# A change to a kernel

A Trainium2 kernel in raw Bass. Each change is traced through the code before it is run; then its result is given, and at the end why.

## The inputs

From the reference program:

~~~python
kernel_name = 'mk_perceiver_d2_seqx_r8_75a08e'
~~~

The reference program's inputs, by name, type and shape:

~~~text
x: float32 [8, 32, 256]
ctx_2048: float32 [8, 512, 256]
mask_BxS2_bk0: bool [8, 512]
L0_xattn_ln_w: float32 [256]
L0_xattn_ln_b: float32 [256]
L0_xattn_wq: float32 [2048, 256]
L0_xattn_wq_scale: float32 []
L0_xattn_q_in_scale: float32 [256]
L0_xattn_wqx: float32 [2048, 256]
L0_xattn_wqx_scale: float32 []
L0_xattn_qx_in_scale: float32 [256]
L0_xattn_wk: float32 [1024, 256]
L0_xattn_wk_scale: float32 []
L0_xattn_k_in_scale: float32 [256]
L0_xattn_wv: float32 [1024, 256]
L0_xattn_wv_scale: float32 []
L0_xattn_v_in_scale: float32 [256]
L0_xattn_w_kv_x: float32 [2048, 256]
L0_xattn_qln_w: float32 [128]
L0_xattn_qln_b: float32 [128]
L0_xattn_kln_w: float32 [128]
L0_xattn_kln_b: float32 [128]
L0_xattn_qxln_w: float32 [128]
L0_xattn_qxln_b: float32 [128]
L0_xattn_kxln_w: float32 [128]
L0_xattn_kxln_b: float32 [128]
L0_xattn_wproj: float32 [256, 4096]
L0_xattn_proj_w_scale: float32 []
L0_xattn_proj_in_scale: float32 []
L0_xattn_proj_smooth: float32 [4096]
L0_attn_Wxproj: float32 [129, 256]
L0_attn_Winproj: float32 [64, 256]
L0_attn_Woutproj: float32 [256, 64]
L0_attn_conv_w: float32 [256, 1, 4]
L0_attn_conv_b: float32 [256]
L0_attn_A_log: float32 [64]
L0_attn_D: float32 [256]
L0_ffn_Wr: float32 [256, 8]
L0_ffn_Wg: float32 [8, 256, 256]
L0_ffn_Wu: float32 [8, 256, 256]
L0_ffn_Wd: float32 [8, 256, 256]
L1_attn_Wq: float32 [256, 256]
L1_attn_Wk: float32 [256, 64]
L1_attn_Wv: float32 [256, 64]
L1_attn_Wo: float32 [256, 256]
L1_ffn_lut: float32 [16]
L1_ffn_gate_idx: int32 [688, 256]
L1_ffn_up_idx: int32 [688, 256]
L1_ffn_down_idx: int32 [256, 688]
~~~

## The kernel

This version passes the check below. Parts that the changes do not touch are left out, as marked.

~~~python
from contextlib import ExitStack
import concourse.bass as bass
from concourse import mybir
fp32 = mybir.dt.float32
fp32r = mybir.dt.float32r
bf16 = mybir.dt.bfloat16
u16 = mybir.dt.uint16
u8 = mybir.dt.uint8
i32 = mybir.dt.int32
ALU = mybir.AluOpType
ACT = mybir.ActivationFunctionType
AX = mybir.AxisListType.X
DS = bass.DynSlice
B, S, C, NK = 8, 32, 256, 512
T = B * S
TT, CT, KT = T // 128, C // 128, NK // 128
G, HPG, D = 8, 2, 128
NH = G * HPG
NCH = 6
VARIANT = [0, 0, 1, 3, 3, 2]
SCALED = [0, 1, 3, 2]
EPS = 1e-5
SSM = 64
NE = 8
INTER, IPAD = 688, 768
IT = IPAD // 128
# ... lines 27 to 33 stand in the diff
                  ("kln_b", 1), ("qxln_w", 1), ("qxln_b", 1), ("kxln_w", 1), ("kxln_b", 1), ("smooth", 2 * NH),
                  ("conv_w", 4 * CT), ("conv_b", CT), ("ssm_d", CT), ("w_scale", 4), ("proj_w_scale", 1),
                  ("proj_in_scale", 1), ("lut", LUTN), ("a_log", 1)]:
    COL[_name] = slice(_n, _n + _w)
    _n += _w
NVEC = _n
CONST, _n = {}, 0
for _name, _w in [("ident", 128), ("ones", 128), ("center", 128), ("mixed", S), ("cos", S), ("sin", S), ("iota", LUTN)]:
    CONST[_name] = slice(_n, _n + _w)
    _n += _w
NCONST = _n
FRONT, LOOP, LAST, TAIL, LATE = range(5)
WORDS = [
    ("consts", NCONST, FRONT, LATE), ("vec", NVEC, FRONT, LATE), ("small", 960, FRONT, LATE),
# ... lines 48 to 51 left out
    ("sq", 512, FRONT, LAST), ("qfront", 1024, FRONT, LAST),
# ... lines 53 to 55 left out
    ("raw", 2 * TT * 1024, FRONT, FRONT), ("xs", 4 * CT * T, FRONT, FRONT), ("lnT", CT * T, FRONT, FRONT),
    ("kT", G * T, FRONT, FRONT), ("v", TT * 1024, FRONT, FRONT), ("attn", 4 * 512, FRONT, FRONT),
    ("s", 2 * KT * NK, LOOP, LAST, "wch"), ("catx", NH * T, LOOP, LAST, "zu"),
    ("px", CT * NH * 64, LOOP, LAST, "catc"), ("qtmp", 1280, LOOP, LAST, "catc"),
    ("vecs", 5 * NK, LOOP, LAST, "raw"), ("ctx_hi1", CT * NK, LOOP, LAST, "raw"),
    ("keys", B * KT * C, TAIL, LATE, "catc"),
    ("lutw", NLUT, LOOP, LATE, "xs"), ("luttmp", 3 * CT * IPAD, LOOP, LATE),
# ... lines 63 to 65 left out
    ("hpad", CT * B * (S + 3), TAIL, TAIL),
# ... lines 67 to 69 left out
    ("rotact", 4 * 1024, LATE, LATE), ("probs", 2 * TT * NK, LATE, LATE),
]
def place():
# ... lines 73 to 83 left out
    return at, max(p + w for p, w, _, _ in done)
# ... lines 85 to 97 left out
def build(nc, io, out):
    ctx = ExitStack()
    with ctx:
        at, words = place()
        size = {name: w for name, w, *_ in WORDS}
        size["A"], at["A"] = size["A_first"] + size["A_last"], at["A_first"]
        def tensor(name, dtype):
            with ExitStack() as stack:
                if at[name]:
                    stack.enter_context(nc.sbuf_tensor(f"below_{name}_{dtype}", [128, at[name]], fp32))
                return stack.enter_context(nc.sbuf_tensor(f"{name}_{dtype}", [128, size[name]], dtype))
        tensors = {(name, fp32): tensor(name, fp32) for name in size}
        for name in ("wkc", "wkT", "ctx_hi0", "ctx_hi1", "ctxT_ring", "A_hi", "A", "catx", "A_first", "beta", "gu_a", "gu_b", "gu_hi", "hT_hi",
# ... lines 111 to 113 left out
        def sem(name):
            return ctx.enter_context(nc.semaphore(name))
        def buf(name, *dims, skip=0, dtype=fp32):
            n = 1
            for d in dims:
                n *= d
            wide = {fp32: 1, fp32r: 1, i32: 1, bf16: 2, u8: 4}[dtype]
            v = tensors[name, dtype if dtype == fp32r else fp32][:, skip:skip + -(-n // wide)]
            if dtype not in (fp32, fp32r):
                v = v.bitcast(dtype)
            if len(dims) == 2:
                return v.rearrange("p (a b) -> p a b", a=dims[0])
            if len(dims) == 3:
                return v.rearrange("p (a b c) -> p a b c", a=dims[0], b=dims[1])
            return v
        def bank(n, *dims):
            v = PS[:, n * 512:(n + 1) * 512]
            if len(dims) == 2:
                return v[:, 0:dims[0] * dims[1]].rearrange("p (a b) -> p a b", a=dims[0])
            if len(dims) == 3:
                return v[:, 0:dims[0] * dims[1] * dims[2]].rearrange("p (a b c) -> p a b c", a=dims[0], b=dims[1])
            return v
        consts, vec = buf("consts", NCONST), buf("vec", NVEC)
        def const(name):
            return consts[:, CONST[name]]
        def col(name, i=0):
            return vec[:, COL[name].start + i:COL[name].start + i + 1]
        ident, ones = const("ident"), const("ones")
        _at = [0]
        def small(*dims):
# ... lines 144 to 146 left out
            v = buf("small", *dims, skip=_at[0])
# ... lines 148 to 169 left out
        h, hT = buf("h", TT, C), buf("hT", CT, T)
        ld_const, ld_x, ld_wkn, ld_wkT, ld_wvT = (sem(n) for n in ("ld_const", "ld_x", "ld_wkn", "ld_wkT", "ld_wvT"))
        ld_chunk = [sem("ld_chunk0"), sem("ld_chunk1")]
        ld_wpc, ld_wpx = sem("ld_wpc"), sem("ld_wpx")
        ld_idx = [sem("ld_idx0"), sem("ld_idx1"), sem("ld_idx2")]
# ... lines 175 to 180 stand in the diff
        wpx_hi_ready, wpx_split = sem("wpx_hi_ready"), sem("wpx_split")
        wk_hi_ready, wk_split = sem("wk_hi_ready"), sem("wk_split")
        ctx_hi_ready, ctx_split, A_hi_ready, A_split = (sem(n) for n in ("ctx_hi_ready", "ctx_split", "A_hi_ready",
                                                                         "A_split"))
        z_act, deviations, y_core = (sem(n) for n in ("z_act", "deviations", "y_core"))
        xs_ready, wk_centered, bk_ready = sem("xs_ready"), sem("wk_centered"), sem("bk_ready")
        proj_full, proj_read = sem("proj_full"), sem("proj_read")
        z_ready = sem("z_ready")
        ring_full = sem("ring_full")
        ring_read = {"act": sem("ring_read_act"), "dve": sem("ring_read_dve")}
        shifted_core, exp_core, weights_core = (sem(n) for n in ("shifted_core", "exp_core", "weights_core"))
        core_full, core_added = sem("core_full"), sem("core_added")
        eps_ready, loop_over = sem("eps_ready"), sem("loop_over")
        ld_ctxT, ld_ctx = [sem("ld_ctxT0"), sem("ld_ctxT1")], [sem("ld_ctx0"), sem("ld_ctx1")]
        kx_full, sq_ready, krstd_ready, krs_ready, beta_turned = (sem(n) for n in ("kx_full", "sq_ready", "krstd_ready",
                                                                                   "krs_ready", "beta_turned"))
        st_full, scaled, sum_read, mxf_ready, tr_full, m_ready, mb_full = (sem(n) for n in (
            "st_full", "scaled", "sum_read", "mxf_ready", "tr_full", "m_ready", "mb_full"))
        shifted, p_ready, psum_ready, sum_full, r_ready, pctx, px_ready = (sem(n) for n in (
            "shifted", "p_ready", "psum_ready", "sum_full", "r_ready", "pctx", "px_ready"))
        v_full, v_read, catx_ready, proj_out = (sem(n) for n in ("v_full", "v_read", "catx_ready", "proj_out"))
        idx_ready, bits_ready, lut_leaf, lut_term = (sem(n) for n in ("idx_ready", "bits_ready", "lut_leaf", "lut_term"))
        lut_added = [sem("lut_added0"), sem("lut_added1"), sem("lut_added2")]
        def chunk_reads(n, q):
            return 4 * (n - (n > 2)) + q + 1
        class Steps:
# ... lines 207 to 215 left out
            def over(self, turns):
                assert self.k == self.per, self.k
                self.base, self.k = self.start + turns * self.per, 0
# ... lines 219 to 233 left out
        def act_rstd(act, step, n, k, src=None, scale=1.0):
            act.wait_ge(ln_var, k + 1)
            step(nc.scalar.activation(rs0[:, 0:n], mv[:, 0:n, 1] if src is None else src, ACT.Ln, scale=scale, bias=eps))
            nc.scalar.activation(rs0[:, 0:n], rs0[:, 0:n], ACT.Exp, scale=-0.5).then_inc(ln_rstd, 1)
        y_bf = buf("qfront", 1024, dtype=bf16)
# ... lines 239 to 251 stand in the diff
        wch = [buf("wch", CT, 1024), buf("wch", CT, 1024, skip=2048)]
        wpc = buf("zu", NH, C)
        raw = [buf("raw", TT, 1024), buf("raw", TT, 1024, skip=2048)]
        RAW_SLOT = {0: 0, 1: 1, 2: 0, 3: 1, 4: 0}
        lnT, xs = buf("lnT", CT, T), buf("xs", 4, CT, T)
        zlnT, kT, v = buf("zu", 8, T), buf("kT", G, T), buf("v", TT, 1024)
        zq = [zlnT, buf("xs", 8, T)]
        at_s = [buf("attn", 16, 32, skip=1024 * n) for n in range(2)]
        at_p = [buf("attn", 16, 32, skip=1024 * n + 512) for n in range(2)]
        y_all = [buf("wch", 8, T, skip=2048 + 1024 * n, dtype=bf16) for n in range(2)]
# ... lines 262 to 264 left out
        A = buf("A", B, CT, NH * S)
        beta = buf("beta", 4, T)
        ctxT = [buf("ctxT_ring", CT, NK), buf("ctxT_ring", CT, NK, skip=CT * NK)]
        keysr = [buf("ctx_ring", KT, C), buf("ctx_ring", KT, C, skip=KT * C)]
        sS = [buf("s", KT, NK), buf("s", KT, NK, skip=KT * NK)]
        sq = buf("sq", 1024, dtype=bf16)
        mx, nm, R = buf("vecs", 512), buf("vecs", 512, skip=512), buf("vecs", 512, skip=1024)
        ps2 = buf("vecs", 2, 512, skip=1536)
        px = buf("px", CT, NH, 64)
        catx = buf("catx", NH, T, dtype=fp32r)
# ... lines 275 to 284 left out
        ctx_lo = [buf("ctxT_ring", CT, NK, skip=k * CT * NK, dtype=fp32r) for k in range(2)]
        A_hi = buf("A_hi", CT, NK, dtype=fp32r)
        A_lo = buf("A", B, CT, NH * S, dtype=fp32r)
# ... lines 288 to 290 left out
        busy = consts[:, 0:256].bitcast(bf16)
        def keep_clock(n, nb):
            for _ in range(n):
                nc.tensor.matmul(bank(nb), busy[:, 0:128], busy, start=True, stop=True)
        def loop_pe(pe, turn, mix_core, scores_core):
            def step(b, k, pair=None, prev=True, more=True, late_pair=None):
                scores(b, k)
                if prev:
                    mix(b - 1, 1 - k, 0)
                maxima(b)
                if prev:
                    mix(b - 1, 1 - k, 1)
                    total(b - 1)
                spread(b)
                if pair is not None:
                    values(pair, 0)
                    values(pair, 1)
                if late_pair is not None:
                    keys(b + 1, 1 - k, range(2))
                    values(late_pair, 0)
                    values(late_pair, 1)
                    keys(b + 1, 1 - k, range(2, KT))
                elif more:
                    keys(b + 1, 1 - k)
# ... lines 315 to 336 left out
            def keys(b, k, tiles=range(KT)):
                pe.wait_ge(ctx_split, b + 1)
                for t in tiles:
                    n = 4 * b + t
                    for hf in range(2):
                        if not (isinstance(b, int) and n == 0):
                            pe.wait_ge(sq_ready, 2 * n + hf - 1)
                        last = product(bank(hf), k, t, wk_hi[:, :, hf * 512:hf * 512 + 512],
                                       wk_lo[:, :, hf * 512:hf * 512 + 512])
# ... lines 346 to 360 left out
            def spread(b):
                pe.wait_ge(m_ready, b + 1)
                for j in range(4):
                    last = nc.tensor.transpose(bank(4, 4, 128)[:, j, :], mshift[:, j:j + 1].broadcast_to([128, 128]), ident)
# ... lines 365 to 379 left out
            def project_core(parts):
# ... lines 381 to 383 left out
                for part in parts:
                    pe.wait_ge(catc_ready, part + 1)
# ... lines 386 to 391 left out
            def project_out(j, heads, after):
                pe.wait_ge(catx_ready, after)
                for i in heads:
                    if j == 0 and i % 4 == 0:
                        pe.wait_ge(wpx_split, i // 4 + 1)
                    cat = catx[:, i, j * 128:j * 128 + 128]
# ... lines 398 to 401 left out
            def values(p, hf):
                if hf == 0:
# ... lines 404 to 407 left out
                for g in range(4 * hf, 4 * hf + 4):
                    for c in range(CT):
                        last = nc.tensor.matmul(bank(3 if hf else 7)[:, (g % 4) * 128:(g % 4 + 1) * 128],
# ... lines 411 to 436 left out
            def values_of(k, nb, groups):
                for g in groups:
                    for c in range(CT):
                        last = nc.tensor.matmul(bank(nb)[:, g * 64:(g + 1) * 64], wvT[:, c, g * D:(g + 1) * D],
                                                px[:, c, 2 * g:2 * g + 2, k * S:(k + 1) * S],
# ... lines 442 to 453 left out
            for hf in range(2):
                pe.wait_ge(px_ready, 16 + hf)
                values_of(1, 7 if hf else 3, range(4 * hf, 4 * hf + 4))
# ... lines 457 to 462 left out
        def loop_act(act, self_step, read_queries, core_exponentials, smooth):
# ... lines 464 to 466 left out
            def squares(b, k, t):
# ... lines 468 to 470 left out
                for hf in range(2):
                    act.wait_ge(kx_full, 2 * n + hf + 1)
                    if not (isinstance(b, int) and n == 0):
                        act.wait_ge(sq_ready, 2 * n + hf - 1)
                    for g in range(4):
                        last = nc.scalar.activation(sq[:, (4 * hf + g) * D:(4 * hf + g + 1) * D],
                                                    bank(hf)[:, g * D:(g + 1) * D], ACT.Square,
                                                    accum_out=ssq[:, k, t, 4 * hf + g:4 * hf + g + 1])
# ... lines 479 to 485 left out
            def step(b, k, prev=True, more=True, next_context=True):
                if more:
                    split_A(act, b + 1)
                if b:
                    for m in range(3):
                        leaf(act, b - 1, m)
                if prev:
                    inverse(b - 1)
                if next_context:
                    split_context(b + 2, k)
                if more:
                    for t in range(KT):
                        squares(b + 1, 1 - k, t)
                    key_rstd(b + 1, 1 - k)
                exponentials(b, k)
# ... lines 501 to 534 left out
        def leaf(act, k, m):
# ... lines 536 to 541 left out
            nc.scalar.activation(lutt[:, m, :], low_bit[:, m, :], ACT.Identity, scale=lut_gap[:, k:k + 1],
                                 bias=col("lut", 2 * k)).then_inc(lut_leaf, 1)
# ... lines 544 to 560 left out
        def lo_of_A(dve, b):
            dve.wait_ge(A_hi_ready, b + 1)
            nc.vector.tensor_tensor(A_lo[:, b, :, :], A[:, b, :, :], A_hi, ALU.subtract).then_inc(A_split, 1)
        def lo_of_context(dve, b, k):
            dve.wait_ge(ctx_hi_ready, b + 1)
            nc.vector.tensor_tensor(ctx_lo[k], ctxT[k], ctx_hi[k], ALU.subtract).then_inc(ctx_split, 1)
        def loop_dve(dve, self_step, quantize_core):
            def score_tiles(b, k):
                for t in range(KT):
# ... lines 570 to 573 left out
                    nc.vector.tensor_tensor(sS[k][:, t, :].rearrange("p (g q) -> p g q", g=G), score_bank(b, t, G, 64),
                                            krs[:, k, t, :].unsqueeze(2).broadcast_to([128, G, 64]), ALU.mult)\
# ... lines 576 to 583 left out
            def split_weights():
                for i in range(4):
                    dve.wait_ge(wpx_hi_ready, i + 1)
                    nc.vector.tensor_tensor(wpx_lo[:, 4 * i:4 * i + 4, :], wpx[:, 4 * i:4 * i + 4, :],
                                            wpx_hi[:, 4 * i:4 * i + 4, :], ALU.subtract).then_inc(wpx_split, 1)
            def step(b, k, pair=None, next_context=True, late_pair=None):
                score_tiles(b, k)
                lo_of_A(dve, b + 1)
                sums(b - 1, 1 - k)
                maxima(b)
                term(dve, b - 1, 0)
                shift(b, k)
                normalise(b - 1, 1 - k)
                if pair is not None:
                    read_values(pair, 0)
                    quantize_values(pair, 0)
                if next_context:
                    lo_of_context(dve, b + 2, k)
                if b == 4:
                    split_weights()
                term(dve, b - 1, 1)
                if pair is not None:
                    read_values(pair, 1)
                    quantize_values(pair, 1)
                term(dve, b - 1, 2)
                if late_pair is not None:
                    for hf in range(2):
                        read_values(late_pair, hf)
                        quantize_values(late_pair, hf)
                key_scale(b + 1, 1 - k)
# ... lines 614 to 636 left out
            def turn_beta():
                dve.wait_ge(catc_ready, 2)
# ... lines 639 to 656 left out
            def maxima(b):
# ... lines 658 to 660 left out
                nc.vector.tensor_tensor(mshift, mbeta, offset[:, b, :], ALU.subtract).then_inc(m_ready, 1)
            def shift(b, k):
                dve.wait_ge(mb_full, b + 1)
                nc.vector.tensor_tensor(sS[k], sS[k], bank(4).unsqueeze(1).broadcast_to([128, KT, 512]), ALU.subtract)\
                    .then_inc(shifted, 1)
            def normalise(b, k):
# ... lines 667 to 670 left out
                dve.wait_ge(pctx, 2 * b + 2)
                if k == 0 and not (isinstance(b, int) and b == 0):
                    dve.wait_ge(v_full, b)
                for c in range(CT):
                    nc.vector.tensor_tensor(px[:, c, :, k * S:(k + 1) * S], bank(5 + c, NH, S),
                                            R.rearrange("p (a q) -> p a q", a=NH), ALU.mult).then_inc(px_ready, 1)
            def read_values(p, hf):
                dve.wait_ge(v_full, 2 * p + hf + 1)
                src = bank(3 if hf else 7, 8, 64)
                y = y_q.rearrange("p (a q) -> p a q", a=8)
                nc.vector.tensor_tensor(y, src, inv_smooth[:, NH + 8 * hf:NH + 8 * hf + 8].unsqueeze(2)
                                        .broadcast_to([128, 8, 64]), ALU.mult).then_inc(v_read, 1)
            def quantize_values(p, hf):
                heads = slice(8 * hf, 8 * hf + 8)
                dve.wait_ge(v_read, 2 * p + hf + 2)
                self_step(nc.vector.tensor_scalar(y_q, y_q, FP8_MAX, -FP8_MAX, ALU.min, ALU.max))
                dst = catx[:, heads, DS(2 * S * p, 2 * S)]
                self_step(nc.vector.tensor_scalar(e_q.bitcast(u16), y_q.bitcast(u16), 0x7F80,
# ... lines 689 to 696 stand in the diff
            first_step()
            dve.wait_ge(bits_ready, 3)
            step(1, 1)
            step(2, 0)
            step(3, 1, pair=0)
            step(4, 0)
            step(5, 1, pair=1)
            step(6, 0, next_context=False, late_pair=2)
            score_tiles(7, 1)
            sums(6, 0)
            maxima(7)
            shift(7, 1)
            normalise(6, 0)
            sums(7, 1)
# ... lines 711 to 725 stand in the diff
            dve.wait_ge(r_ready, 8)
            self_step(nc.vector.scalar_tensor_tensor(nm, bank(2), -1.0, R, ALU.mult, ALU.mult))
            self_step(nc.vector.scalar_tensor_tensor(R, nm, 2.0, R, ALU.add, ALU.mult))
            dve.wait_ge(pctx, 15)
            nc.vector.tensor_tensor(px[:, 0, :, S:2 * S], bank(5, NH, S), R.rearrange("p (a q) -> p a q", a=NH),
# ... lines 731 to 734 left out
            for hf in range(2):
                heads = slice(8 * hf, 8 * hf + 8)
                nc.vector.tensor_tensor(px[:, 1, heads, S:2 * S], bank(6, NH, S)[:, heads, :],
                                        R.rearrange("p (a q) -> p a q", a=NH)[:, heads, :], ALU.mult).then_inc(px_ready, 1)
            term(dve, LUT_STEPS, 2)
            for hf in range(2):
                dve.wait_ge(v_full, 8 + hf)
                quantize_heads(7, 7 if hf else 3, slice(8 * hf, 8 * hf + 8))
                if hf == 0:
# ... lines 744 to 746 left out
            dve.wait_ge(catx_ready, 9)
# ... lines 748 to 750 left out
        def ssm(*dims):
# ... lines 752 to 754 left out
            view = buf("moe", *dims, skip=o_[0])
            o_[0] += n
            return view
        w_ssm, w_ssmo = buf("ssmw", CT, 4 * SSM), buf("ssmw", C, skip=4 * CT * SSM)[0:SSM, :]
        hpad, xc, diagD = buf("hpad", CT, B, S + 3), ssm(CT, T), ssm(CT, 128)
        sx, sy, sz, su, sa = (ssm(T)[0:SSM, :] for _ in range(5))
        wr = buf("ssmw", CT, NE, skip=4 * CT * SSM + C)
        assert o_[0] <= 2 * 2 * CT * T, o_
        wgu = [buf(name, 2, CT * C, skip=2 * k * CT * C) for name in ("gu_a", "gu_b") for k in range(2)]
        wdn = buf("down", NE, CT * C)
        wgu_lo = [buf(name, 2, CT * C, skip=2 * k * CT * C, dtype=fp32r) for name in ("gu_a", "gu_b") for k in range(2)]
        wgu_hi = [buf("gu_hi", 2, CT * C, skip=2 * k * CT * C, dtype=fp32r) for k in range(2)]
        hT_hi, hT_lo = buf("hT_hi", CT, T, dtype=fp32r), buf("hT_lo", CT, T, dtype=fp32r)
        hT_hi_ready, hT_split, gu_hi_ready, gu_split = (sem(n) for n in (
            "hT_hi_ready", "hT_split", "gu_hi_ready", "gu_split"))
        sg = [buf("moe", CT, T, skip=2 * k * CT * T) for k in range(2)]
        am = [buf("moe", CT, T, skip=(2 * k + 1) * CT * T) for k in range(2)]
        mask = buf("mask", TT, NK)
        negm = buf("mask", TT, NK, skip=TT * NK)
# ... lines 774 to 776 left out
        pT = buf("probs", TT, KT * 128, skip=TT * NK)
        r_ = [0]
        def rot(*dims):
            n = 1
            for d in dims:
                n *= d
            view = buf("rot", *dims, skip=r_[0])
            r_[0] += n
            return view
# ... lines 786 to 791 stand in the diff
        oT = buf("probs", 2, T, skip=1024)
        sgf, hm = buf("ffn", IT, T), buf("ffn", IT, T, skip=IT * T)
        ld_w = {n: sem("ld_" + n) for n in ("ssm", "keysT", "keys", "mask", "rot")}
        ld_e, ld_down = [sem(f"ld_experts{n}") for n in range(4)], sem("ld_down")
        first_ready, x_ready, turned, hT_ready, diag_d, hpad_zero = (sem(n) for n in (
            "first_ready", "x_ready", "turned", "hT_ready", "diag_d", "hpad_zero"))
        ssm_p, conv_ready, ssm_x, soft_in, soft_out, decay, hm_ready, ssm_out_full = (sem(n) for n in (
            "ssm_p", "conv_ready", "ssm_x", "soft_in", "soft_out", "decay", "hm_ready", "ssm_out_full"))
        route_full, gap_ready, gap_exp, gu_full, silu_ready, act_ready, down_full, moe_added = (sem(n) for n in (
            "route_full", "gap_ready", "gap_exp", "gu_full", "silu_ready", "act_ready", "down_full", "moe_added"))
        mask_ready, sc_full, sc_shift, sc_exp, pt_full, pt_ready, read_full = (sem(n) for n in (
            "mask_ready", "sc_full", "sc_shift", "sc_exp", "pt_full", "pt_ready", "read_full"))
        qkv_full, rot_ready, v_ready, rsc_full, rsc_shift, rsc_exp, rp_ready, rmix_full, oT_ready, wo_full = (
            sem(n) for n in ("qkv_full", "rot_ready", "v_ready", "rsc_full", "rsc_shift", "rsc_exp", "rp_ready",
                             "rmix_full", "oT_ready", "wo_full"))
        ffn_full, ffn_silu, ffn_ready, ffn_out, stored = (sem(n) for n in (
            "ffn_full", "ffn_silu", "ffn_ready", "ffn_out", "stored"))
        oT_ready_act, pt_ready_act = sem("oT_ready_act"), sem("pt_ready_act")
# ... lines 810 to 817 left out
        TURNED = {(1, 0): 5, (1, 1): 6, (2, 0): 6, (2, 1): 3, (3, 0): 2, (3, 1): 3, (4, 0): 4, (4, 1): 5, (5, 0): 1, (5, 1): 1}
        SCORED, PROBED, READ, KEYED, ASKED, VALUED = (6, 7), (0, 1), (2, 3), (6, 1), (7, 2), (0, 3)
# ... lines 820 to 822 left out
        def tail_sync(sp):
# ... lines 824 to 833 left out
            for j in range(TT):
                for b4 in range(4):
                    sp.dma_start(mask_raw[32 * b4:32 * b4 + 32, j, :],
                                 io["mask"][4 * j + b4:4 * j + b4 + 1, :].broadcast_to([32, NK // 4])).then_inc(ld_w["mask"], 16)
# ... lines 838 to 855 left out
        def tail_pe(pe):
            def turn_half(k, j):
                pe.wait_ge(ln_done, 2 * k + j)
                for c in range(CT):
                    last = nc.tensor.transpose(bank(TURNED[k, j], CT, 128)[:, c, :], h[:, j, c * 128:c * 128 + 128], ident)
                last.then_inc(turned, 1)
            turn_half(1, 0)
            keep_clock(8, 7)
# ... lines 864 to 866 left out
            for i in (2, 0, 1):
                o = bank(2 + i // 2)[0:SSM, (i % 2) * T:(i % 2) * T + T]
                for c in range(CT):
                    last = nc.tensor.matmul(o, w_ssm[:, c, i * SSM:(i + 1) * SSM], hpad[:, c, :, 3:S + 3],
# ... lines 871 to 889 left out
            keep_clock(11, 6)
# ... lines 891 to 950 left out
            def read_scores(j):
                pe.wait_ge(hT_ready, 4 + j)
                for c in range(CT):
                    for b in range(4 * j, 4 * j + 4):
                        q0 = 32 * (b % 4)
                        last = nc.tensor.matmul(bank(SCORED[j])[q0:q0 + 32, :], hT[:, c, b * S:b * S + S], keysT_all[:, c, b, :],
# ... lines 957 to 983 left out
            def rotary_inputs(j):
                t = slice(128 * j, 128 * j + 128)
                pe.wait_ge(hT_ready, 6 + j)
                for a in range(2):
                    for c in range(CT):
                        last = nc.tensor.matmul(bank(KEYED[j], 4, 128)[:, a, :], wk_r[:, a * CT + c, :], hT[:, c, t],
                                                start=c == 0, stop=c == CT - 1)
                last.then_inc(qkv_full, 1)
                for a in range(4):
                    for c in range(CT):
                        last = nc.tensor.matmul(bank(ASKED[j], 4, 128)[:, a, :], wq_r[:, c, a * 128:(a + 1) * 128],
# ... lines 995 to 1000 left out
            def rotary_scores(j):
                pe.wait_ge(rot_ready, j + 1)
                if j:
                    pe.wait_ge(rsc_shift, 1)
                for g in range(4):
                    for b in range(4 * j, 4 * j + 4):
                        q0 = 32 * (b % 4)
                        last = nc.tensor.matmul(bank(4 + g)[q0:q0 + 32, 0:128],
                                                kr[32 * g:32 * g + 32, b * S:b * S + S],
                                                qr[32 * g:32 * g + 32, :, b * S:b * S + S], start=True, stop=True)
# ... lines 1011 to 1039 left out
            keep_clock(8, 2)
# ... lines 1041 to 1080 left out
        def tail_act(act, step):
# ... lines 1082 to 1087 left out
            for c in range(CT):
                last = nc.scalar.activation(diagD[:, c, :], ident, ACT.Copy, scale=col("ssm_d", c))
            last.then_inc(diag_d, 1)
            first_rstd(1)
            step(nc.scalar.activation(negA[0:SSM, :], col("a_log")[0:SSM, :], ACT.Exp))
# ... lines 1093 to 1145 left out
            def turn_heads(j):
                act.wait_ge(rmix_full, j + 1)
                for b4 in range(4):
                    last = nc.scalar.copy(oT[:, :, 128 * j + 32 * b4:128 * j + 32 * b4 + 32], bank(MIXED[j][b4], 8, 2, S)[:, 0])
# ... lines 1150 to 1187 left out
        def tail_dve(dve, step):
            def norm():
                dve.wait_ge(x_ready, XC["ssm"])
                stats(dve, step, TT, [x[:, j, :] for j in range(TT)], 8)
                for j in range(TT):
                    nc.vector.tensor_scalar(h[:, j, :], x[:, j, :], mv[:, j, 0:1], rs[:, j:j + 1],
                                            ALU.subtract, ALU.mult).then_inc(ln_done, 1)
# ... lines 1195 to 1198 left out
                step(nc.vector.tensor_scalar(var[:, j:j + 1], mv[:, j, 1:2], EPS, None, ALU.add))
            def first_normal(j):
                dve.wait_ge(ln_rstd, 7 + j)
                newton(dve, step, rs[:, j:j + 1], rs0[:, j:j + 1], var[:, j:j + 1], nt[:, j:j + 1])
                nc.vector.tensor_scalar(h[:, j, :], x[:, j, :], mv[:, j, 0:1], rs[:, j:j + 1], ALU.subtract, ALU.mult)\
# ... lines 1204 to 1214 stand in the diff
            nc.vector.memset(hpad[:, :, :, 0:3], 0.0).then_inc(hpad_zero, 1)
            dve.wait_ge(first_ready, 1)
            first_stats(0)
            first_normal(0)
            dve.wait_ge(proj_out, 2)
# ... lines 1220 to 1231 left out
            for c in range(CT):
                last = nc.vector.tensor_scalar(xcv[:, c], hpad[:, c, :, 0:S], col("conv_w", 4 * c), col("conv_b", c),
                                               ALU.mult, ALU.add)
            step(last)
            for k in range(1, 4):
                for c in range(CT):
                    last = nc.vector.scalar_tensor_tensor(xcv[:, c], hpad[:, c, :, k:S + k], col("conv_w", 4 * c + k),
# ... lines 1239 to 1253 left out
            def lo_of_experts(e):
                dve.wait_ge(gu_hi_ready, e + 1)
                nc.vector.tensor_tensor(wgu_lo[e % 4], wgu[e % 4], wgu_hi[e % 2], ALU.subtract).then_inc(gu_split, 1)
# ... lines 1257 to 1262 left out
            for j in range(TT):
                t = slice(128 * j, 128 * j + 128)
                dve.wait_ge(hT_hi_ready, 1 + j)
                nc.vector.tensor_tensor(hT_lo[:, :, t], hT[:, :, t], hT_hi[:, :, t], ALU.subtract).then_inc(hT_split, 1)
            lo_of_experts(1)
            dve.wait_ge(route_full, 1)
            iota = const("iota")[:, 0:NE].unsqueeze(1).broadcast_to([128, TT, NE])
            step(nc.vector.tensor_scalar(iota8, iota, float(NE), None, ALU.add))
            step(nc.vector.tensor_copy(logit, bank(7, TT, NE)))
            def over(a):
                return a.unsqueeze(2).broadcast_to([128, TT, NE])
# ... lines 1274 to 1281 left out
            nc.vector.tensor_tensor(gate2[:, 1, :], top[:, 1, :], top[:, 0, :], ALU.subtract).then_inc(gap_ready, 1)
# ... lines 1283 to 1314 left out
            def half_normal(k, j):
                dve.wait_ge(ln_rstd, 2 * k + 4 + j)
                newton(dve, step, rs[:, j:j + 1], rs0[:, j:j + 1], var[:, j:j + 1], nt[:, j:j + 1])
                nc.vector.tensor_scalar(h[:, j, :], x[:, j, :], mv[:, j, 0:1], rs[:, j:j + 1], ALU.subtract, ALU.mult)\
                    .then_inc(ln_done, 1)
            def read_half(k, j):
                dve.wait_ge(turned, 2 * k - 1 + j)
                nc.vector.tensor_copy(hT[:, :, 128 * j:128 * j + 128], bank(TURNED[k, j], CT, 128)).then_inc(hT_ready, 1)
# ... lines 1323 to 1374 left out
            read_weights(1)
            half_normal(4, 0)
            read_half(4, 0)
            add_read(1)
            half_stats(4, 1)
            half_normal(4, 1)
# ... lines 1381 to 1400 stand in the diff
                src = PS[:, 2048:4096].rearrange("p (g q) -> p g q", g=4)[:, :, 0:128]
                step(nc.vector.transpose(rs_[:, m, :].rearrange("p (g a) q -> p g (a q)", g=4), src))
                step(nc.vector.tensor_reduce(amax[:, m], rs_[:, m, :], AX, ALU.max))
                nc.vector.tensor_tensor(rs_[:, m, :], rs_[:, m, :], amax[:, m].unsqueeze(2).broadcast_to([128, 16, 32]),
                                        ALU.subtract).then_inc(rsc_shift, 1)
            def rotary_sums(j):
# ... lines 1407 to 1410 left out
            def rotary_weights(j):
                m = slice(16 * j, 16 * j + 16)
                step(nc.vector.tensor_tensor(rp_[:, m, :], rs_[:, m, :], asum[:, m].unsqueeze(2)
                                             .broadcast_to([128, 16, 32]), ALU.mult))
# ... lines 1415 to 1454 left out
        def _(sp):
            sp.dma_start(x, io["x"]).then_inc(ld_x, 16)
            sp.dma_start(vec, io["vectors"]).then_inc(ld_vec, 16)
            sp.dma_start(consts, io["consts"]).then_inc(ld_const, 16)
# ... lines 1459 to 1493 left out
        @block.tensor
        def _(pe):
            def ring(name, i=0):
                u = RING_AT[name] + i
                if u >= 4:
# ... lines 1499 to 1512 stand in the diff
                for q in quarters:
                    j, hf = q // 2, q % 2
                    if n == 0 and q == 3:
                        pe.wait_ge(lnT_kept, 1)
                    if n == 3:
# ... lines 1518 to 1520 left out
                    for c in range(CT):
                        last = nc.tensor.matmul(bank(q), xs[:, VARIANT[n], c, j * 128:j * 128 + 128],
                                                wch[n % 2][:, c, hf * 512:hf * 512 + 512],
# ... lines 1524 to 1582 left out
            for i in range(4):
                nc.tensor.matmul(bank(ring("center", i)), const("center"), wkn[:, i * 512:(i + 1) * 512],
# ... lines 1585 to 1602 left out
        def _(act):
# ... lines 1604 to 1606 left out
            def read_ring(name, i, dst, **kw):
                u = RING_AT[name] + i
                act.wait_ge(ring_full, u + 1)
                nc.scalar.activation(dst, bank(4 + u % 4, *dst.shape[1:]) if len(dst.shape) > 2 else bank(4 + u % 4),
                                     ACT.Copy, **kw).then_inc(ring_read["act"], 1)
            def read_chunk(n, quarters=range(4)):
                for q in quarters:
                    j, hf = q // 2, q % 2
# ... lines 1615 to 1619 left out
                    dst = v if n == 5 else raw[RAW_SLOT[n]]
                    nc.scalar.activation(dst[:, j, hf * 512:hf * 512 + 512], bank(q), ACT.Copy,
                                         scale=col("w_scale", VARIANT[n])).then_inc(proj_read, 1)
            def read_beta(n):
                read_ring(f"beta{n}", 0, beta[:, 2 * n:2 * n + 2, :])
            def read_products(n, items):
                for i in items:
# ... lines 1627 to 1629 left out
                    nc.scalar.activation(A[:, :, c, h0 * S:(h0 + 2) * S].rearrange("p b (h s) -> p b h s", h=2),
                                         bank(4 + u % 4, 2, B, S).rearrange("p h b s -> p b h s"), ACT.Copy)\
# ... lines 1632 to 1641 left out
            def read_turn(n, dst, w, b):
                for i in range(4):
                    act.wait_ge(ring_full, RING_AT[f"turn{n}"] + i + 1)
                    src = bank(4 + (RING_AT[f"turn{n}"] + i) % 4, 2, T)
                    nc.scalar.activation(dst[:, 2 * i:2 * i + 2, :], src, ACT.Identity, scale=col(w), bias=col(b))\
# ... lines 1647 to 1653 left out
            for i in range(4):
                read_ring("center", i, wkc[:, 2 * i:2 * i + 2, :], scale=col("kxln_w"))
# ... lines 1656 to 1700 left out
                        last.then_inc(y_core, 1)
                act.wait_ge(y_core, 2 * n + 2)
                nc.scalar.activation(nt[:, 31:32], nt[:, 0:1], ACT.Copy).then_inc(ring_read["act"], 4)
            loop_act(act, step, read_queries, core_exponentials, smooth)
            tail_act(act, step)
# ... lines 1706 to 1711 stand in the diff
            tail_pool(pool, step)
        @block.vector
        def _(dve):
            step = Steps(dve, dve_step)
            dve.wait_ge(ld_x, 16)
# ... lines 1717 to 1727 left out
            for j in range(TT):
                last = nc.vector.tensor_scalar(h0[:, j, :], x[:, j, :], mv[:, j, 0:1], rs[:, j:j + 1],
                                               ALU.subtract, ALU.mult)
            last.then_inc(ln_done, 1)
            dve.wait_ge(ld_vec, 16)
            step(nc.vector.reciprocal(inv_scale, vec[:, COL["in_scale"]]))
            by_variant = inv_scale.rearrange("p (n c) -> p n c", n=4)
            for name, folded in (("ln_w", in_gain), ("ln_b", in_bias)):
                last = nc.vector.tensor_tensor(folded.rearrange("p (n c) -> p n c", n=4), by_variant,
                                               vec[:, COL[name]].unsqueeze(1).broadcast_to([128, 4, CT]), ALU.mult)
            step(last)
            def scaled_input(n, turned):
                yv = y_bf[:, 0:CT * T].rearrange("p (c t) -> p c t", c=CT)
                for c in range(CT):
                    i = n * CT + c
                    last = nc.vector.tensor_scalar(yv[:, c, :], turned[:, c, :], in_gain[:, i:i + 1],
                                                   in_bias[:, i:i + 1], ALU.mult, ALU.add)
                if n == 0:
                    last.then_inc(x_read, 1)
                    dve.wait_ge(x_read, 1)
# ... lines 1748 to 1756 stand in the diff
            key_heads = wkT.rearrange("p c (g d) -> p (c g) d", g=G)
            key_means = amax[:, 0:CT * G]
            def key_weight_means():
                dve.wait_ge(ld_wkT, 16)
                step(nc.vector.tensor_reduce(key_means, key_heads, AX, ALU.add))
                step(nc.vector.tensor_scalar(key_means, key_means, 1.0 / D, None, ALU.mult))
            def center_key_weights():
                nc.vector.tensor_tensor(key_heads, key_heads, key_means.unsqueeze(2).broadcast_to([128, CT * G, D]),
                                        ALU.subtract).then_inc(wk_centered, 1)
            def read_chunk(n, quarters):
                if n == 2:
                    dve.wait_ge(ring_full, RING_AT["turn0"] + 4)
                dst = v if n == 5 else raw[RAW_SLOT[n]]
                for q in quarters:
                    j, hf = q // 2, q % 2
                    dve.wait_ge(proj_full, 4 * n + q + 1)
                    nc.vector.tensor_scalar(dst[:, j, hf * 512:hf * 512 + 512], bank(q),
                                            col("w_scale", VARIANT[n]), None, ALU.mult).then_inc(chunk_read, 1)
# ... lines 1775 to 1784 left out
            def head_variances(n):
                k = ZORDER.index(n)
                step(nc.vector.tensor_tensor(mv[:, :, 0], st[:, :, 1], st[:, :, 4], ALU.add))
                step(nc.vector.tensor_tensor(mv[:, :, 1], st[:, :, 1], st[:, :, 4], ALU.subtract))
# ... lines 1789 to 1814 left out
            step(nc.vector.tensor_tensor(lut_gap, table[:, :, 1], table[:, :, 0], ALU.subtract))
            step(nc.vector.tensor_tensor(pscale, col("proj_w_scale"), col("proj_in_scale"), ALU.mult))
            nc.vector.tensor_copy(bk, col("kxln_b").broadcast_to([128, 32])).then_inc(bk_ready, 1)
# ... lines 1818 to 1839 left out
            nc.vector.tensor_tensor(wk_lo, wkT, wk_hi, ALU.subtract).then_inc(wk_split, 1)
# ... lines 1841 to 1845 left out
            def core_scores(low):
# ... lines 1847 to 1856 left out
                nc.vector.tensor_tensor(at_s[low], at_s[low], amax[:, 0:16].unsqueeze(2).broadcast_to([128, 16, 32]),
                                        ALU.subtract).then_inc(shifted_core, 1)
            def core_weights(low):
                dve.wait_ge(exp_core, low + 1)
                step(nc.vector.tensor_reduce(asum[:, 0:16], at_p[low], AX, ALU.add))
                step(nc.vector.reciprocal(asum[:, 0:16], asum[:, 0:16]))
                step(nc.vector.tensor_tensor(at_p[low], at_p[low], asum[:, 0:16].unsqueeze(2)
                                             .broadcast_to([128, 16, 32]), ALU.mult))
                nc.vector.transpose(at_s[low].rearrange("p a q -> p (a q)"), at_p[low].rearrange("p a q -> p (a q)"))\
                    .then_inc(weights_core, 1)
            def quantize_core(n):
                dve.wait_ge(y_core, n + 1)
                y4 = y_all[n // 2][:, 4 * (n % 2):4 * (n % 2) + 4, :].rearrange("p a t -> p (a t)")
                step(nc.vector.tensor_scalar(y_bf, y4, FP8_MAX, -FP8_MAX, ALU.min, ALU.max))
                round_fp8(step, 4 * T, catc_flat[n]).then_inc(catc_ready, 1)
            core_scores(0)
            lo_of_A(dve, 0)
            core_weights(0)
            core_scores(1)
            core_weights(1)
            loop_dve(dve, step, quantize_core)
            tail_dve(dve, step)
def kernel(**inputs):
# ... lines 1880 to 1895 left out
    for n in ("wqx_scale", "wk_scale", "wv_scale", "wq_scale", "proj_w_scale", "proj_in_scale"):
        cols += [np.broadcast_to(a[X + n].reshape(1, 1), (128, 1))]
    cols += [np.broadcast_to(a["L1_ffn_lut"].reshape(1, LUTN), (128, LUTN))]
# ... lines 1899 to 1903 left out
    ang = (np.arange(S, dtype=f32)[None, :] * np.where(d < 8, inv.astype(f32)[np.minimum(d // 2, 3)], 0)[:, None]).astype(f32)
    cos, sin = np.cos(ang), np.sin(ang)
    sin = sin * np.where(d % 2 == 0, -1.0, 1.0)[:, None]
    mixed = np.where((np.arange(128) % 32 < 16)[:, None], cos, sin)
    consts = np.ascontiguousarray(np.concatenate([
        np.eye(128), np.ones((128, 128)), np.eye(128) - 1.0 / D, mixed, cos, sin,
        np.broadcast_to(np.arange(LUTN)[None, :], (128, LUTN))], 1).astype(f32))
# ... lines 1911 to 1914 left out
    def heads(w, n):
# ... lines 1916 to 1921 left out
    wq, wk, wv = heads(a["L1_attn_Wq"], 4), heads(a["L1_attn_Wk"], 1), heads(a["L1_attn_Wv"], 1)
# ... lines 1923 to 1929 left out
    wx = np.concatenate([wx[:, :2 * SSM], np.broadcast_to(wx[:, 2 * SSM:], (C, SSM)), a[M + "Winproj"].T], 1)
    mask = a["mask_BxS2_bk0"].view(np.int32)
    arrays = {
        "consts": consts, "vectors": vectors, "x": tiles(a["x"].reshape(T, C)),
# ... lines 1934 to 1955 left out
    return r.results[0]["out_x"].transpose(1, 0, 2).reshape(B, S, C)
~~~

## The check

Each version is built for the chip and then run in the instruction-level simulator with its race detector on. The run must end, and the outputs must be finite and agree with the reference within bounds. A version can fail by a data race, a semaphore race, a deadlock, NaN or inf, wrong values, a read of memory that it has not written, or a refusal by the build. The simulator fills memory that was never written with NaN and refuses most reads of bytes that still belong to an earlier tile.

## Change 1, to the kernel above

~~~diff
--- before.py
+++ after.py
@@ -27,7 +27,7 @@
 LUTN = 16
 NLUT = 3 * CT * IPAD
 FP8_MAX = 448.0
-ROUND = 1.5 * 2.0 ** 20
+ROUND = 1.5 * 2.0 ** 4
 FP8_MIN_NORMAL = 2.0 ** -6
 COL, _n = {}, 0
 for _name, _w in [("ln_w", CT), ("ln_b", CT), ("in_scale", 4 * CT), ("qln_w", 1), ("qln_b", 1), ("kln_w", 1),
@@ -175,6 +175,7 @@
         dve_step, act_step, pool_step = sem("dve_step"), sem("act_step"), sem("pool_step")
         ln_var, ln_rstd, ln_done = sem("ln_var"), sem("ln_rstd"), sem("ln_done")
         low_full, low_read = sem("low_full"), sem("low_read")
+        warm_ready = sem("warm_ready")
         ld_vec, x_turned, x_read, lnT_kept, chunk_read = (sem(n) for n in ("ld_vec", "x_turned", "x_read", "lnT_kept",
                                                                          "chunk_read"))
         catc_ready = sem("catc_ready")
@@ -239,13 +240,12 @@
         m_bf = buf("qfront", 1024, skip=512, dtype=bf16)
         catc_flat = [buf("catc", 4 * T, skip=4 * T * n) for n in range(4)]
         y_q, e_q, m_q = (buf("qtmp", 512, skip=256 * i, dtype=bf16) for i in range(3))
-        t_q = buf("qtmp", 512, skip=768)
         def round_fp8(step, n, dst):
             step(nc.vector.tensor_scalar(m_bf[:, 0:n].bitcast(u16), y_bf[:, 0:n].bitcast(u16), 0x7F80, None,
                                          ALU.bitwise_and))
             step(nc.vector.tensor_scalar(m_bf[:, 0:n], m_bf[:, 0:n], FP8_MIN_NORMAL, ROUND, ALU.max, ALU.mult))
-            step(nc.vector.tensor_tensor(dst, y_bf[:, 0:n], m_bf[:, 0:n], ALU.add))
-            return nc.vector.tensor_tensor(dst, dst, m_bf[:, 0:n], ALU.subtract)
+            step(nc.vector.tensor_tensor(y_bf[:, 0:n], y_bf[:, 0:n], m_bf[:, 0:n], ALU.add))
+            return nc.vector.tensor_tensor(dst, y_bf[:, 0:n], m_bf[:, 0:n], ALU.subtract)
         wkn = buf("raw", G * C, skip=2048)
         wkc = buf("zu", G, C, skip=8 * T)
         wkT, wvT = buf("wkT", CT, G * D), buf("wvT", CT, G * D)
@@ -689,8 +689,8 @@
                                                   None, ALU.bitwise_and))
                 self_step(nc.vector.tensor_scalar(m_q, e_q, FP8_MIN_NORMAL, ROUND, ALU.max,
                                                   ALU.mult))
-                self_step(nc.vector.tensor_tensor(t_q, y_q, m_q, ALU.add))
-                nc.vector.tensor_tensor(dst, t_q.rearrange("p (a q) -> p a q", a=8),
+                self_step(nc.vector.tensor_tensor(y_q, y_q, m_q, ALU.add))
+                nc.vector.tensor_tensor(dst, y_q.rearrange("p (a q) -> p a q", a=8),
                                         m_q.rearrange("p (a q) -> p a q", a=8), ALU.subtract)\
                     .then_inc(catx_ready, 1)
             nc.vector.memset(nt[:, 29:30], 0.0).then_inc(v_read, 1)
@@ -711,15 +711,15 @@
             dve.wait_ge(core_added, 1)
             def quantize_heads(b, nb, heads):
                 n = heads.stop - heads.start
-                y, e, m, t = (v[:, 0:n * S] for v in (y_q, e_q, m_q, t_q))
+                y, e, m = (v[:, 0:n * S] for v in (y_q, e_q, m_q))
                 self_step(nc.vector.tensor_tensor(y.rearrange("p (a q) -> p a q", a=n), bank(nb, NH, S)[:, heads, :],
                                                   inv_smooth[:, NH + heads.start:NH + heads.stop].unsqueeze(2)
                                                   .broadcast_to([128, n, S]), ALU.mult))
                 self_step(nc.vector.tensor_scalar(y, y, FP8_MAX, -FP8_MAX, ALU.min, ALU.max))
                 self_step(nc.vector.tensor_scalar(e.bitcast(u16), y.bitcast(u16), 0x7F80, None, ALU.bitwise_and))
                 self_step(nc.vector.tensor_scalar(m, e, FP8_MIN_NORMAL, ROUND, ALU.max, ALU.mult))
-                self_step(nc.vector.tensor_tensor(t, y, m, ALU.add))
-                nc.vector.tensor_tensor(catx[:, heads, b * S:(b + 1) * S], t.rearrange("p (a q) -> p a q", a=n),
+                self_step(nc.vector.tensor_tensor(y, y, m, ALU.add))
+                nc.vector.tensor_tensor(catx[:, heads, b * S:(b + 1) * S], y.rearrange("p (a q) -> p a q", a=n),
                                         m.rearrange("p (a q) -> p a q", a=n), ALU.subtract).then_inc(catx_ready, 1)
             term(dve, LUT_STEPS, 0)
             term(dve, LUT_STEPS, 1)
@@ -786,6 +786,7 @@
         wq_r, wk_r, wv_r, wo_r = rot(CT, 512), rot(2 * CT, 128), rot(CT, 256), rot(2, C)
         qr = buf("rotact", 4, T)
         kr, kt2 = buf("rotact", T, skip=2048), buf("rotact", T, skip=2304)
+        kr_kt2 = buf("rotact", 2, T, skip=2048)
         vr = buf("rotact", TT, 256, skip=2560)
         rs_ = buf("probs", 32, 32)
         rp_ = buf("rotact", 32, 32, skip=3072)
@@ -1204,11 +1205,7 @@
                     .then_inc(ln_done, 1)
             def pad_half(j):
                 dve.wait_ge(turned, j + 1)
-                o = bank(TURNED[1, j], CT, 128)
-                for c in range(CT):
-                    last = nc.vector.tensor_copy(hpad[:, c, 4 * j:4 * j + 4, 3:S + 3],
-                                                 o[:, c, :].rearrange("p (b s) -> p b s", b=4))
-                return last
+                return nc.vector.tensor_copy(hpad[:, :, 4 * j:4 * j + 4, 3:S + 3], bank(TURNED[1, j], CT, 4, S))
             def read_turned(j):
                 dve.wait_ge(turned, 3 + j)
                 nc.vector.tensor_copy(hT[:, :, j * 128:j * 128 + 128], bank(TURNED[2, j], CT, 128)).then_inc(hT_ready, 1)
@@ -1381,20 +1378,17 @@
             def rotate_keys(j):
                 t = slice(128 * j, 128 * j + 128)
                 dve.wait_ge(qkv_full, 3 * j + 1)
-                k1, k2 = (v[:, t].rearrange("p (b s) -> p b s", b=4) for v in (kr, kt2))
-                o1, o2 = (bank(KEYED[j], 4, 4, S)[:, a] for a in range(2))
-                cos, sin = (const(name).unsqueeze(1).broadcast_to([128, 4, S]) for name in ("cos", "sin"))
-                nc.vector.tensor_tensor(k1, o1, cos, ALU.mult)
-                step(nc.vector.tensor_tensor(k2, o2, sin, ALU.mult))
+                both = kr_kt2[:, :, t].rearrange("p a (b s) -> p a b s", b=4)
+                turns = consts[:, CONST["cos"].start:CONST["sin"].stop].rearrange("p (a s) -> p a s", a=2)
+                step(nc.vector.tensor_tensor(both, bank(KEYED[j], 4, 4, S)[:, 0:2],
+                                             turns.unsqueeze(2).broadcast_to([128, 2, 4, S]), ALU.mult))
                 nc.vector.tensor_tensor(kr[:, t], kr[:, t], kt2[:, t], ALU.add)
             def rotate_queries(j):
                 t = slice(128 * j, 128 * j + 128)
-                mixed = const("mixed").unsqueeze(1).broadcast_to([128, 4, S])
+                mixed = const("mixed").unsqueeze(1).unsqueeze(1).broadcast_to([128, 4, 4, S])
                 dve.wait_ge(qkv_full, 3 * j + 2)
-                for a in range(4):
-                    last = nc.vector.tensor_tensor(qr[:, a, t].rearrange("p (b s) -> p b s", b=4),
-                                                   bank(ASKED[j], 4, 4, S)[:, a], mixed, ALU.mult)
-                last.then_inc(rot_ready, 1)
+                nc.vector.tensor_tensor(qr[:, :, t].rearrange("p a (b s) -> p a b s", b=4), bank(ASKED[j], 4, 4, S),
+                                        mixed, ALU.mult).then_inc(rot_ready, 1)
             def rotary_shift(j):
                 m = slice(16 * j, 16 * j + 16)
                 dve.wait_ge(rsc_full, j + 1)
@@ -1499,14 +1493,17 @@
                     who = RING_OWNER[u - 4]
                     pe.wait_ge(ring_read[who], reads(who, u - 3))
                 return 4 + u % 4
+            pe.wait_ge(warm_ready, 1)
+            for _ in range(14):
+                nc.tensor.matmul(bank(0), sq[:, 0:128], sq[:, 0:512], start=True, stop=True)
             pe.wait_ge(ld_const, 16)
-            keep_clock(2, 0)
             pe.wait_ge(ln_done, 1)
             o = bank(3, CT, T)
             for i in range(4):
                 j, c = i // CT, i % CT
                 last = nc.tensor.transpose(o[:, c, j * 128:j * 128 + 128], raw[0][:, j, c * 128:c * 128 + 128], ident)
             last.then_inc(x_turned, 1)
+            keep_clock(3, 0)
             def project(n, quarters=range(4)):
                 pe.wait_ge(xs_ready, SCALED.index(VARIANT[n]) + 1)
                 pe.wait_ge(ld_chunk[n % 2], 16 * (n // 2 + 1))
@@ -1706,6 +1703,7 @@
         @block.gpsimd
         def _(pool):
             step = Steps(pool, pool_step)
+            nc.gpsimd.memset(buf("sq", 256), 0.0).then_inc(warm_ready, 1)
             step(nc.gpsimd.memset(eps, EPS))
             nc.gpsimd.memset(eps_twice, EPS * EPS).then_inc(eps_ready, 1)
             loop_pool(pool, step)
@@ -1748,9 +1746,9 @@
                 else:
                     step(last)
                 step(nc.vector.tensor_scalar(y_bf[:, 0:CT * T], y_bf[:, 0:CT * T], FP8_MAX, -FP8_MAX, ALU.min, ALU.max))
-                step(round_fp8(step, CT * T, xs[:, n].rearrange("p c t -> p (c t)")))
+                step(round_fp8(step, CT * T, y_bf[:, 0:CT * T]))
                 for c in range(CT):
-                    last = nc.vector.tensor_scalar(xs[:, n, c, :], xs[:, n, c, :], col("in_scale", n * CT + c), None,
+                    last = nc.vector.tensor_scalar(xs[:, n, c, :], yv[:, c, :], col("in_scale", n * CT + c), None,
                                                    ALU.mult)
                 last.then_inc(xs_ready, 1)
                 dve.wait_ge(xs_ready, SCALED.index(n) + 1)
~~~

### Trace

1. Hunks in order.
   - `ROUND` goes from 1.5·2^20 to 1.5·2^4.
   - A semaphore `warm_ready` is added.
   - `t_q` (words 768.. of `qtmp`) is removed, and `round_fp8` now adds into `y_bf` and subtracts into `dst`.
   - `quantize_values` and `quantize_heads` add into `y_q` in bf16.
   - `kr_kt2` is a new view of `rotact`.
   - `pad_half` becomes one copy from PSUM to `hpad`.
   - `rotate_keys` and `rotate_queries` become single multiplies over banks `KEYED[j]` and `ASKED[j]`.
   - PE gains 14 matmuls on `sq` into bank 0. `keep_clock(2, 0)` becomes `keep_clock(3, 0)` after the transposes.
   - Pool gains a memset of `sq`.
   - `scaled_input` quantizes in `y_bf` and scales from `yv` into `xs`.

2. Does the smaller constant still round to three mantissa bits? Before, the sum landed in an fp32 buffer (`t_q`, `xs`, `catc_flat`). With |y| in [2^e, 2^(e+1)), m was 1.5·2^(20+e), and the fp32 spacing there is 2^(20+e−23) = 2^(e−3). Now m = 24·2^e and the sum lies between 22·2^e and 26·2^e, so always in the binade from 16·2^e. bf16 carries 7 fraction bits, so its spacing there is 2^(4+e−7) = 2^(e−3), the same grid. VectorE computes in fp32 internally, so y + m is exact before the write and the write does the one rounding. Example: y = 1.1875, m = 24; 25.1875 on a grid of 0.125 is a tie between 25.125 and 25.25, and ties-to-even gives 25.25, hence 1.25. The fp32 form likewise rounded to the even neighbour.

3. Small and large values. `FP8_MIN_NORMAL` floors e at 2^-6, so m = 24·2^-6 and the spacing is 2^-9, the fp8 subnormal step. At 448, e = 256, m = 6144, the sum 6592 is a multiple of 32 and is representable. m itself, 1.5 times a power of two, is exact in bf16. The subtraction gives a multiple of 2^(e−3) of at most four significant bits, so storing it in bf16 `y_bf` in `scaled_input` loses nothing. The values agree with the old ones. Every printed use of `ROUND` has its sum in bf16; any use in the omitted lines cannot be judged, nor any hidden use of `t_q`.

4. `round_fp8` dependencies. The mask step reads `y_bf` and writes `m_bf`, the scale step rewrites `m_bf`, then `step(nc.vector.tensor_tensor(y_bf[:, 0:n], y_bf[:, 0:n], m_bf[:, 0:n], ALU.add))` is passed through `step` before the subtract reads it. The add's output is exactly its input range, element for element, not a shifted overlap. In `scaled_input`, `step(round_fp8(step, CT * T, y_bf[:, 0:CT * T]))` encloses the final subtract before `yv[:, c, :]` is read. `yv` views `y_bf[:, 0:512]` as (2, 256), which matches the flat result. `xs[:, n, c, :]` gets a full write for both c.

5. Is `y_bf` overwritten too early now? In `scaled_input` the reads of `yv` precede `last.then_inc(xs_ready, 1)` and `dve.wait_ge(xs_ready, SCALED.index(n) + 1)`, so the next turn is fenced explicitly. In `quantize_core` the final subtract reads `y_bf` and increments only `catc_ready`; a following call's first instruction writes `y_bf` on the same engine. The same shape occurs with `y_q`: for `late_pair=2`, `quantize_values(2, 0)` ends with a subtract reading `y_q`, then `read_values(2, 1)` waits for `v_full` 6 and writes `y_q`. Previously the subtract read `t_q`, so this write-after-read is new.

6. Following that: both are VectorE instructions. The Trainium skill's TensorE page makes this queue strict FIFO, and its VectorE page describes a pipeline flush after each op before the next proceeds. The warning attached is about a later read seeing an unfinished write. Here the later instruction writes and the earlier one reads; the earlier stream has entered the pipe before the later instruction can emit a result. The VectorE page does say that an instruction which is not held starts earlier than the flush, so the remaining risk is whether the detector demands a semaphore for it. The added bytes are not shared with another engine in the printed lines. `quantize_heads` repeats the pattern between hf 0 and 1, with the same answer.

7. `m_q` and `m_bf` after the final subtract: their next writes come after at least one `step` in the next call, as before. `quantize_values` uses `y_q.rearrange("p (a q) -> p a q", a=8)`: 512 elements as 8×64, equal to `dst` with `DS(2*S*p, 2*S)`. `quantize_heads` with n = 8 uses 256 elements, 8×32. Shapes match.

8. `pad_half`: the destination is [128, 2, 4, 32] with steps 280, 35, 1; the source is `bank(TURNED[1, j], CT, 4, S)`, steps 128, 32, 1. Source offset c·128 + b·32 + s is the old `o[:, c, :]` split by b. For j = 0 it writes batches 0–3, for j = 1 batches 4–7. The one returned instruction now covers both c.

9. `rotate_keys`: `kr` is at word 2048 and `kt2` at 2304, and T = 256, so `kr_kt2[:, 0]` and `[:, 1]` are those two. `cos` and `sin` are adjacent in `CONST`, so `turns` is (2, 32), broadcast to [128, 2, 4, 32]. `bank(KEYED[j], 4, 4, S)[:, 0:2]` has the same shape. Three free dims fit the three 3-D patterns which the Trainium skill's page on DVE scalar operands gives for this layout, the partition count being separate. One input is in PSUM and one in SBUF, which is legal. The `step` stays before the add of the halves.

10. `rotate_queries`: `mixed` goes to [128, 1, 1, 32] and is broadcast to [128, 4, 4, 32]; `qr[:, :, t]` splits to that shape. `rot_ready` still rises once per j, now after all four a.

11. PE warm-up: who writes `sq[:, 0:512]`? `buf("sq", 256)` is 256 fp32 words, exactly 512 bf16 values, zeroed by Pool, and `then_inc(warm_ready, 1)` is met by `pe.wait_ge(warm_ready, 1)`. Pool waits on nothing before it, so no cycle forms. `sq` lives FRONT to LAST, so no FRONT buffer should share it. ACT's later writes wait for `kx_full`, raised by PE long after these matmuls.

12. Bank 0: all 14 matmuls write 512 fp32 columns, one bank, and the data are finite. `keep_clock(3, 0)` reads `consts` after `ld_const` 16 and writes bank 0 before `project` does, on the same queue. The transposes use bank 3. `x_turned` fires on the last transpose, before the added matmuls, so its reader touches a different bank.

13. Weighing. Arithmetic, shapes and cross-engine waits hold in every printed place. The riskiest new access is the write of `y_q` in `read_values(2, 1)` behind the subtract that reads it; VectorE's in-order queue closes it. Second is an unseen use of `ROUND` with an fp32 sum, which would give wrong values. The forecast is a pass.

Verdict before the run: it passes the check (chance of passing: 80 in 100).

### Result

The version failed with a data race.

~~~text
RaceCondition: Single-core race (core 0)
WRITE(qfront_dt.float32) without proper synchronization with prior op READ(qfront_dt.float32) which is DVE instruction #293, but this WRITE is only synchronized with DVE instructions through #292.
Prior Instruction I-3624 : DVE TensorTensor wait:S[dve_step]>=109 out=[dt.float32@catc_dt.float32_set+2048:[[4096, 128], [1, 1024]]] in=[dt.bfloat16@qfront_dt.float32_set:[[2048, 128], [1, 1024]], dt.bfloat16@qfront_dt.float32_set+1024:[[2048, 128], [1, 1024]]] op=AluOpType.subtract  update:S[catc_ready]++1
Current Instruction I-3626 : DVE TensorScalarPtr wait:S[y_core]>=4 out=[dt.bfloat16@qfront_dt.float32_set:[[2048, 128], [1, 1024]]] in=[dt.bfloat16@wch_dt.float32_set+7168:[[8192, 128], [1, 1024]], 448, -448] op0=AluOpType.min reverse0=False op1=AluOpType.max reverse1=False apply_transpose=False is_tensor_scalar_addr=False is_scalar_tensor_tensor=False is_tensor_tensor_scan=False negate_second_output=False  update:S[dve_step]++1
~~~

## Trying a fix

Step 5 found it. Subtract I-3624 is `quantize_core(2)` (#293, `catc` offset 2048); min/max I-3626 is `quantize_core(3)` (`y_core` 4), ordered only through #292. A repair waits for `catc_ready` n; `y_q` needs `catx_ready` likewise in `read_values` and `quantize_heads`.

~~~diff
--- before.py
+++ after.py
@@ -677,4 +677,6 @@
             def read_values(p, hf):
                 dve.wait_ge(v_full, 2 * p + hf + 1)
+                if 2 * p + hf:
+                    dve.wait_ge(catx_ready, 2 * p + hf)
                 src = bank(3 if hf else 7, 8, 64)
                 y = y_q.rearrange("p (a q) -> p a q", a=8)
@@ -710,5 +712,8 @@
             sums(7, 1)
             dve.wait_ge(core_added, 1)
+            catx_made = [6]
             def quantize_heads(b, nb, heads):
+                dve.wait_ge(catx_ready, catx_made[0])
+                catx_made[0] += 1
                 n = heads.stop - heads.start
                 y, e, m = (v[:, 0:n * S] for v in (y_q, e_q, m_q))
@@ -1865,4 +1870,6 @@
             def quantize_core(n):
                 dve.wait_ge(y_core, n + 1)
+                if n:
+                    dve.wait_ge(catc_ready, n)
                 y4 = y_all[n // 2][:, 4 * (n % 2):4 * (n % 2) + 4, :].rearrange("p a t -> p (a t)")
                 step(nc.vector.tensor_scalar(y_bf, y4, FP8_MAX, -FP8_MAX, ALU.min, ALU.max))
~~~

Each new wait names the count raised by the preceding subtract on the same engine, so the scratch is free before its rewrite and no cycle forms. Six `quantize_values` calls precede `quantize_heads`, and the final printed wait for 9 likely fits that count. The risk is a left-out increment of `catx_ready`, an unseen use of `ROUND` or `t_q`, or another race that the first one hid; a pass is the likelier outcome. Chance of passing: 85 in 100.

The patched version passed the check.

The run confirms that the catc_ready wait removes the reported pair and that the patched version passes; it was not run on a chip. The patch cures the fault and keeps every part of the change. The y_q waits had no run of their own, so their need is unproven. The start of 6 for `catx_made` counts six printed `quantize_values` calls and assumes that no left-out line raises catx_ready.

## Why change 1 failed

The deciding rule comes from the message: queue order on VectorE does not count as synchronization; a wait that covers the reader's completion does. Before the change the last reader of `y_bf` and of `y_q` was the add, inside `step(...)` or `self_step(...)`, so a completion wait already stood before the next overwrite.

For a chip the harm is unclear: the VectorE page of the Trainium skill measures stale reads after a write, while this case is an overwrite after a read.

The trace in hindsight. Step 6 went wrong. Step 5 had found the place: "a following call's first instruction writes `y_bf` on the same engine". Step 6 closed it with strict FIFO and the pipeline flush, though it admitted that "the remaining risk is whether the detector demands a semaphore for it". Neither the queue's order nor the flush is a semaphore wait that the detector counts, and step 6 itself noted that an instruction which is not held starts earlier than the flush.

The printed code showed the needed form. `scaled_input` raises `xs_ready` on VectorE and then runs `dve.wait_ge(xs_ready, SCALED.index(n) + 1)` on VectorE before `y_bf` is reused. Step 5 named that fence and did not ask why the other functions lack one.

Of the two scratch buffers, step 13 then ranked only `y_q` and let "in-order queue" close it. The grid arithmetic of steps 2 and 3 holds, except that step 3 writes "floors e at 2^-6" and "e = 256" where step 2's notation has 2^e.

To carry over. When a change makes an operation work in place and drops a temporary, find the new last reader of each buffer and require a completion wait that covers that reader, or an explicit drain, before the next write, even on the same VectorE queue.
